# A change to a kernel

A Trainium2 kernel in raw Bass for eight cores. Each change is traced through the code before it is run; then its result is given, and at the end why.

## The inputs

From the reference program:

~~~python
kernel_name = 'mk_macaron_d1_jaxref_1024_a3c2a1'
def setup_inputs(seed: int = 0):
    np.random.seed(seed)
    _w = jnp.asarray
    def _L0_attn_setup():
        import jax, jax.numpy as jnp
        import numpy as np
        import math
        N_HEADS, D_HEAD, D_MODEL = (16, 64, 1024)
        B, S = (4, 2048)
        NEG_MASK = -100000.0
        key = jax.random.key(seed)
        ks = jax.random.split(key, 9)
        bound = math.sqrt(6.0 / (D_MODEL + D_HEAD))
        def w(k):
            return jax.random.uniform(k, (N_HEADS, D_MODEL, D_HEAD), jnp.float32, -bound, bound)
        return {'x': jax.random.normal(ks[0], (B, S, D_MODEL), jnp.float32), 'Q_w': w(ks[1]), 'Q_b': jnp.zeros((N_HEADS, D_HEAD), jnp.float32), 'K_w': w(ks[2]), 'K_b': jnp.zeros((N_HEADS, D_HEAD), jnp.float32), 'V_w': w(ks[3]), 'V_b': jnp.zeros((N_HEADS, D_HEAD), jnp.float32), 'O_w': jax.random.uniform(ks[4], (N_HEADS, D_HEAD, D_MODEL), jnp.float32, -bound, bound), 'O_b': jnp.zeros((D_MODEL,), jnp.float32)}
    _L0_attn_in = _L0_attn_setup()
    def _L0_ffn_setup():
        import jax, jax.numpy as jnp
        import numpy as np
        D_MODEL, D_FF, RANK = (1024, 4096, 256)
        B, S = (4, 4096)
        key = jax.random.key(seed)
        ks = jax.random.split(key, 7)
        return {'x': jax.random.normal(ks[0], (B, S, D_MODEL), dtype=jnp.float32), 'U1': jax.random.normal(ks[1], (D_MODEL, RANK), dtype=jnp.float32) * 0.02, 'V1': jax.random.normal(ks[2], (RANK, D_FF), dtype=jnp.float32) * 0.02, 'b1': jnp.zeros((D_FF,), dtype=jnp.float32), 'U2': jax.random.normal(ks[3], (D_FF, RANK), dtype=jnp.float32) * 0.02, 'V2': jax.random.normal(ks[4], (RANK, D_MODEL), dtype=jnp.float32) * 0.02, 'b2': jnp.zeros((D_MODEL,), dtype=jnp.float32)}
    _L0_ffn_in = _L0_ffn_setup()
    _d = {
        "L0_attn_x": _L0_attn_in["x"],
        "L0_attn_Q_w": _L0_attn_in["Q_w"],
        "L0_attn_Q_b": _L0_attn_in["Q_b"],
        "L0_attn_K_w": _L0_attn_in["K_w"],
        "L0_attn_K_b": _L0_attn_in["K_b"],
        "L0_attn_V_w": _L0_attn_in["V_w"],
        "L0_attn_V_b": _L0_attn_in["V_b"],
        "L0_attn_O_w": _L0_attn_in["O_w"],
        "L0_attn_O_b": _L0_attn_in["O_b"],
        "L0_ffn_U1": _L0_ffn_in["U1"],
        "L0_ffn_V1": _L0_ffn_in["V1"],
        "L0_ffn_b1": _L0_ffn_in["b1"],
        "L0_ffn_U2": _L0_ffn_in["U2"],
        "L0_ffn_V2": _L0_ffn_in["V2"],
        "L0_ffn_b2": _L0_ffn_in["b2"],
    }
    _x0 = _d["L0_attn_x"]
    _d["L0_attn_x"] = jax.random.normal(jax.random.fold_in(jax.random.key(seed), 1), (8, 2048, 1024), dtype=_x0.dtype)
    del _x0
    return _d
~~~

## The kernel

This version passes the check below. Parts that the changes do not touch are left out, as marked.

~~~python
import itertools
import numpy as np
import ml_dtypes
import concourse.bass as bass
import concourse.mybir as mybir
from concourse.bass_utils import run_bass_kernel_spmd
F32 = mybir.dt.float32
BF16 = mybir.dt.bfloat16
AF = mybir.ActivationFunctionType
OP = mybir.AluOpType
AX = mybir.AxisListType
S = 2048
D = 1024
NM = D // 128
NP = 8
# ... lines 16 to 18 left out
TC = 512
NCH = S // TC
EPS = 1e-5
KB = 1024
C_B1, C_B2, C_QB, C_KB, C_OB, NCOL = 0, 32, 40, 48, 56, 64
class Queue:
# ... lines 25 to 28 left out
        self.items = []
        self.passed = {}
    def need(self, *tokens):
        for t in tokens:
            if t is None:
                continue
            if isinstance(t, list):
                self.need(*t)
                continue
            sem, val = t
            if self.passed.get(id(sem), 0) >= val:
                continue
            self.passed[id(sem)] = val
            self.items.append(lambda e, sem=sem, val=val: e.wait_ge(sem, val))
    def do(self, fn):
        self.n += 1
        self.items.append(lambda e, fn=fn: fn(e).then_inc(self.sem, 1))
        return (self.sem, self.n)
    def run(self, fn):
        self.items.append(fn)
# ... lines 49 to 53 left out
class Landing:
    def __init__(self, nc, name):
        self.sem = nc.alloc_semaphore("d_" + name)
        self.n = 0
    def load(self, q, out, src):
        self.n += 16
        q.items.append(lambda e, out=out, src=src: e.dma_start(out, src).then_inc(self.sem, 16))
        return (self.sem, self.n)
def build_nc(debug=()):
# ... lines 63 to 70 left out
    d_wq = dram("wq", [NP, 128, NM, 128])
    d_wk = dram("wk", [NP, 128, NM, 128])
    d_wv = dram("wv", [NP, 128, NM, 128])
# ... lines 74 to 77 left out
    d_cf = dram("cf", [128, 2, 128])
# ... lines 79 to 84 left out
    s_mu = dram("smu", [NCH, TC], F32, "Internal")
    dbg = {n: dram("dbg_" + n, [NCH, 128, NM, TC], kind="ExternalOutput") for n in debug}
    PE, ACT, DVE, POOL, SP = (Queue(nc, n) for n in ("pe", "act", "dve", "pool", "sp"))
# ... lines 88 to 93 left out
    def at(name, shape, dt, off):
        return nc.alloc_sbuf_tensor_at(name, [128] + shape, dt, offset=off)
    R_X, R_YB, R_AT = region(64 * KB), region(32 * KB), region(32 * KB)
    R_V, R_QK, R_PT, R_W = region(24 * KB), region(24 * KB), region(8 * KB), region(16 * KB)
    R_SQ, R_RS, R_VAR = region(8 * KB), region(4 * KB), region(4 * KB)
    R_C = region(5 * KB)
    x = at("x", [NCH, NM, TC], F32, R_X)
    yb = at("yb", [NCH, NM, TC], BF16, R_YB)
    attn = at("attn", [NCH, NP, TC], BF16, R_AT)
    sq = at("sq", [NM, TC], BF16, R_SQ)
    rstd = at("rstd", [2, TC], F32, R_RS)
    var = at("var", [2, TC], F32, R_VAR)
    cbf = at("cb", [4, 128], BF16, R_C)
    sel = at("cfs", [2, 128], F32, R_C + KB)
# ... lines 108 to 113 stand in the diff
    mask = cbf[:, 2:4, :]
    epsc = small[:, 0:1]
    b2h = small[:, 1:9]
    nmax = small[:, 9:17]
    ucol = small[:, 17:21]
    nbias = small[:, 21:25]
# ... lines 120 to 125 stand in the diff
    t_cb = ld_cb.load(SP, cbf[:, :, :], d_cb)
    ld_x = [[Landing(nc, f"x{c}{i}") for i in range(4)] for c in range(NCH)]
    t_x = [[None] * 4 for _ in range(NCH)]
    def load_x(c, i):
        t_x[c][i] = ld_x[c][i].load(SP, x[:, c, 2 * i:2 * i + 2, :], d_x[c, :, 2 * i:2 * i + 2, :])
    t_eps = POOL.do(lambda e: e.memset(epsc, EPS))
    def ln_cast(c, i, xb, x_ready, free=None, q=DVE):
        q.need(x_ready, free)
        return q.do(lambda e: e.tensor_copy(xb[:, 2 * i:2 * i + 2, :], x[:, c, 2 * i:2 * i + 2, :]))
    def ln_square(q, i, src, ready, free, buf):
        o, a = buf[:, 2 * i:2 * i + 2, :], src[:, 2 * i:2 * i + 2, :]
        q.need(ready, free)
        if q is ACT:
            return q.do(lambda e: e.activation(o, a, AF.Square))
        return q.do(lambda e: e.tensor_tensor(o, a, a, OP.mult))
    def ln_sum(b, tiles, ready):
        PE.need(bank_free[b])
        t = None
        for m in range(NM):
            PE.need(ready[m // 2])
            f = lambda e, m=m: e.matmul(ps[:, b, :], ones, tiles[:, m, :], start=(m == 0), stop=(m == NM - 1))
            if m < NM - 1:
                PE.run(f)
            else:
                t = PE.do(f)
        return t
# ... lines 152 to 155 left out
        bank_free[b1] = ACT.do(lambda e: e.activation(rstd[:, slot, :], ps[:, b1, :], AF.Square))
# ... lines 157 to 159 left out
        bank_free[b2] = DVE.do(lambda e: e.tensor_tensor(var[:, slot, :], ps[:, b2, :], rstd[:, slot, :], OP.subtract))
# ... lines 161 to 180 left out
        bank_free[b] = t
# ... lines 182 to 192 left out
        bank_free[b] = None
# ... lines 194 to 223 left out
    def ffn_v2(F, c, m, b):
# ... lines 225 to 229 left out
        if m == NM - 1:
            F["qm_free"][c % 2] = t
        DVE.need(t, F["t_b2"], F["t_xin"][c, m])
        t = DVE.do(lambda e: e.scalar_tensor_tensor(
            x[:, c, m, :], ps[:, b, :], F["b2"][:, m:m + 1], x[:, c, m, :], OP.add, OP.add))
        bank_free[b] = t
        return t
    def new_ffn(**kw):
        F = dict(t_pb={}, t_gelu={}, t_u2={}, t_qm={}, pb_free=[None, None], qm_free=[None, None],
                 rstd0_free=None, t_xin={})
# ... lines 240 to 246 stand in the diff
    stg = at("stg", [NST, 1024], F32, R_V)
# ... lines 248 to 256 stand in the diff
    def stage(src):
        i = st_n[0] % NST
        st_n[0] += 1
        SP.need(st_free[i])
        return i, ld_st[i].load(SP, stg[:, i, :], src)
    u1_st = [stage(d_u1[i].rearrange("p c r -> p (c r)")) for i in range(2)]
    for i in range(4):
        load_x(0, i)
    t_cols = ld_cols.load(SP, cols[:, :], d_cols)
    t_of = ld_of.load(SP, onef[:, :], d_of)
    F1 = new_ffn(b2=b2c, u1=u1b, v1=v1b, u2=u2b, v2=v2b, hb=hb, pb=pb, qm=qm, t_v1=[None] * 8, t_u2w=[None] * 8)
# ... lines 268 to 271 left out
    def cast_v1u2(j):
        i, t = w_in["v1", j]
        DVE.need(t)
        st_free[i] = F1["t_v1"][j] = DVE.do(lambda e, i=i: e.tensor_copy(
            v1b[:, j].rearrange("p a f -> p (a f)"), stg[:, i, :]))
        i, t = w_in["u2", j]
        POOL.need(t)
        st_free[i] = F1["t_u2w"][j] = POOL.do(lambda e, i=i: e.tensor_copy(
            u2b[:, 4 * j:4 * j + 4, :].rearrange("p c r -> p (c r)"), stg[:, i, :]))
# ... lines 281 to 283 left out
    def center_v2():
        F1["t_v2"], F1["t_v2r"] = [], []
        for r in range(2):
            i, t_ld = w_in["v2", r]
            POOL.need(t_ld)
            F1["t_v2r"].append(POOL.do(lambda e, i=i, r=r: e.tensor_copy(v2r[:, r, :], stg[:, i, :])))
            DVE.need(t_ld)
# ... lines 291 to 297 stand in the diff
            st_free[i] = [t, F1["t_v2r"][r]]
            t = DVE.do(lambda e, r=r: e.tensor_copy(rmb[:, r, :], rmc[:, r:r + 1].broadcast_to([128, 128])))
            F1["t_v2"].append(t)
    def center_b2():
        DVE.need(t_b2h)
        t = DVE.do(lambda e: e.tensor_reduce(small[:, 37:38], b2h, AX.X, OP.add))
        PE.need(t, t_of, bank_free[6])
        t = PE.do(lambda e: e.matmul(ps[:, 6, 0:1], onef[:, :], small[:, 37:38], start=True, stop=True))
        DVE.need(t)
        t = DVE.do(lambda e: e.tensor_copy(mb2, ps[:, 6, 0:1]))
        bank_free[6] = t
# ... lines 309 to 313 left out
        u1_cast.append(DVE.do(lambda e, i=i: e.tensor_copy(
            u1b[:, 4 * i:4 * i + 4, :].rearrange("p c r -> p (c r)"), stg[:, u1_st[i][0], :])))
# ... lines 316 to 334 left out
        st_free[u1_st[i][0]] = t
    bank_free[0] = t
# ... lines 337 to 349 left out
    for i in range(4):
        t1 = pair_mm(5, lambda k: ones, xb0, i, cast0[i])
        if i == 3:
            t2 = pair_mm(6, lambda k: ones, sq, i, sq0[i])
        for m in range(2):
            tk[m] = pair_mm((7, 3)[m], lambda k, m=m: u1b[:, k, 128 * m:128 * (m + 1)], xb0, i, F1["t_u1"])
        if i < 3:
            pair_mm(6, lambda k: ones, sq, i, sq0[i])
    sq_free = t2
    t_r = ln_rstd(0, 1, ln_var(0, 5, t1, 6, t2, None))
# ... lines 360 to 367 stand in the diff
    ACT.do(lambda e: e.activation(small[:, 25:26], epsc, AF.Gelu_apprx_tanh))
    for j in range(3):
        load_v1u2(j)
    cast_v1u2(0)
    u1_evict(F1, 0, (7, 3), tk, t_r)
    load_v1u2(3)
    for i in range(2):
        load_x(1, i)
    DVE.need(t_cols)
    t_b2h = DVE.do(lambda e: e.tensor_scalar(b2h, cols[:, C_B2:C_B2 + 8], 0.5, None, OP.mult))
    t_yb = [None] * NCH
    sq1 = at("sq1", [NM, TC], BF16, R_W + 8 * KB)
    def ln1_prep(c, i):
        t = ln_cast(c, i, yb[:, c], t_x[c][i])
        L.setdefault(("c", c), []).append(t)
        L.setdefault(("s", c), []).append(ln_square(DVE, i, yb[:, c], t, L.get("sq1f"), sq1))
    def ln1_stat(c, b1, b2):
        a = ln_sum(b1, yb[:, c], L["c", c])
        b = ln_sum(b2, sq1, L["s", c])
        L["sq1f"] = b
        L["v", c] = ln_var(0, b1, a, b2, b, F1["rstd0_free"])
        keep_mean(c, b1, a)
# ... lines 390 to 396 stand in the diff
        t = PE.do(lambda e: e.matmul(ps[:, b, :], rmb[:, 1, :], qm[:, c % 2, 1, :], start=False, stop=True))
# ... lines 398 to 423 stand in the diff
        t = ln_rstd(lo, hi, [L.get(("v", c + 1)), L.get(("v2", c - 1))])
        if c >= 1:
            L["r2", c - 1] = t
        if c + 1 < NCH:
            tk = u1_chunk(F1, c + 1, banks, yb[:, c + 1], None)
            L["u1", c + 1] = tk
            u1_evict(F1, c + 1, banks, tk, t)
    L["u1", 0] = tk
    extra = {}
    def put(c, s, fn, *args):
        extra.setdefault(NF * c + s, []).append(lambda: fn(*args))
# ... lines 435 to 483 left out
    ld_sc = [Landing(nc, f"sc{i}") for i in range(4)]
    t_sc = []
    def keep_weights():
        SP.need(F1["t_v1"], F1["t_u2w"], F1["t_u1"], F1["t_v2r"])
        t_sc.extend([ld_sc[0].load(SP, s_v1, v1b[:, :, :, :]), ld_sc[1].load(SP, s_u2, u2b[:, :, :]),
                     ld_sc[2].load(SP, s_u1, u1b[:, :, :]), ld_sc[3].load(SP, s_v2, v2r[:, :, :])])
    put(1, 9, keep_weights)
    V = [at(f"V{i}", [16, 2, 192], BF16, R_V + 12 * KB * i) for i in range(2)]
    QZ = [at(f"QZ{i}", [2, S], BF16, R_QK + 12 * KB * i) for i in range(2)]
    KM = [at(f"KM{i}", [S], BF16, R_QK + 12 * KB * i + 8 * KB) for i in range(2)]
    pt = at("pt", [4, 2, TC], BF16, R_PT)
    wqk = at("wqk", [2, NM, 128], BF16, R_W)
# ... lines 496 to 502 stand in the diff
    t_w = {}
    wq_free = [None, None]
    wv_free = [None]
    vslot_free = [None, None]
    t_V = {}
    t_QK = {}
# ... lines 509 to 514 stand in the diff
    def soon(ns, fn):
        agenda.append((now[0] + ns, fn))
    def run_due(upto=None):
        t = now[0] if upto is None else upto
        for a in [a for a in agenda if a[0] <= t]:
            agenda.remove(a)
            a[1]()
    def main_bank():
        ab_n[0] += 1
        return 6 + ab_n[0] % 2
    def side_bank():
        return 6 + (ab_n[0] + 1) % 2
    def w_load(i, src, free=None):
        SP.need(w_stage_free[i], free)
        return ld_w[i].load(SP, wst[:, i], src)
    def w_cast(i, t_ld, dst, free):
# ... lines 531 to 539 stand in the diff
            f = lambda e, k=k: e.matmul(ps[:, b, :], wqk[:, which, k, :], yb[:, ch, k, :],
                                        start=(k == 0), stop=(k == NM - 1))
            if k < NM - 1:
                PE.run(f)
                yield 1
            else:
# ... lines 546 to 557 stand in the diff
                r = slice(64 * h, 64 * h + 64)
                toks.append(DVE.do(lambda e, r=r, h=h: e.tensor_scalar(
                    QZ[s][r, h, csl], ps[r, b, :], cols[r, C_QB + p:C_QB + p + 1], None, OP.add)))
        elif q is ACT:
            toks.append(ACT.do(lambda e: e.activation(
                KM[s][:, csl], ps[:, b, :], AF.Identity, bias=cols[:, C_KB + p:C_KB + p + 1])))
        else:
            toks.append(DVE.do(lambda e: e.tensor_scalar(
# ... lines 566 to 573 stand in the diff
                    tn = DVE.do(lambda e, r=r, h=h: e.tensor_tensor(
                        nsq[r, n, :], QZ[s][r, h, csl], QZ[s][r, h, csl], OP.mult))
            else:
                tn = DVE.do(lambda e: e.tensor_tensor(nsq[:, n, :], KM[s][:, csl], KM[s][:, csl], OP.mult))
            L["n", p, which, ch] = (n, tn)
        if p == 0:
            squares()
# ... lines 581 to 593 stand in the diff
        bank_free[b] = t
        L["m", p] = t
        yield 1
    def bound(p):
        DVE.need(L["m", p])
        t = DVE.do(lambda e: e.tensor_reduce(ucol[:, 0:2], nmax.rearrange("p (a b) -> p a b", a=2), AX.X, OP.max))
        DVE.need(t)
        t = DVE.do(lambda e: e.scalar_tensor_tensor(ucol[:, 2:3], ucol[:, 0:1], 1e-12, ucol[:, 1:2],
                                                    OP.max, OP.mult))
        DVE.need(t)
        t = DVE.do(lambda e: e.tensor_scalar(ucol[:, 2:3], ucol[:, 2:3], 1e-30, None, OP.max))
        L["b", p] = t
    def bound_root(p):
        ACT.need(L["b", p])
        t = ACT.do(lambda e: e.activation(ucol[:, 3:4], ucol[:, 2:3], AF.Ln))
        ACT.need(t)
        L["u", p] = ACT.do(lambda e: e.activation(ucol[:, 3:4], ucol[:, 3:4], AF.Exp, scale=0.5))
    def bound_out(p):
        b = side_bank()
        PE.need(L["u", p], bank_free[b], t_cf)
        for h in range(2):
            f = lambda e, h=h: e.matmul(ps[:, b, h:h + 1], sel[:, h, :], ucol[:, 3:4], start=True, stop=True)
            if h == 0:
                PE.run(f)
            else:
                t = PE.do(f)
        DVE.need(t, L.get(("qkend", p - 2)))
        t = DVE.do(lambda e: e.tensor_copy(nbias[:, 2 * (p % 2):2 * (p % 2) + 2], ps[:, b, 0:2]))
# ... lines 622 to 629 stand in the diff
            for k in range(NM):
                f = lambda e, k=k, kt=kt, o=o: e.matmul(
                    ps[:, b, o:o + 256], yb[:, kt // 4, k, 128 * (kt % 4):128 * (kt % 4 + 1)],
                    wvb[:, k, :], start=(k == 0), stop=(k == NM - 1))
                if k < NM - 1:
                    PE.run(f)
                    if k % 2:
                        yield 1
                else:
                    t = PE.do(f)
                    if kt == kt0:
                        yield 1
        DVE.need(t, vslot_free[gr % 2], t_vb[0])
        dst = V[gr % 2][:, kt0:kt0 + 2, :, :].rearrange("p t a (h d) -> p (t a) h d", h=3)[:, :, 0:3:2, :]
        td = DVE.do(lambda e: e.tensor_tensor(
            dst, ps[:, b, :].rearrange("p (a h d) -> p a h d", a=4, h=2),
            vbr[:, :].rearrange("p (a h d) -> p a h d", a=4, h=2), OP.add))
        t_V[gr, kt0] = t_V[gr, kt0 + 1] = td
        bank_free[b] = td
        if kt0 == 14:
            wv_free[0] = t
        yield 1
    def norm_mid(p, main, which):
        u = 0
        for _ in main:
            yield 1
            u += 1
            if u == 4:
                for w, ch in which:
                    yield from norm(p, w, ch)
    def go(gen):
        for _ in gen:
            pass
    def wqk_load(p, which):
        L["wl", p, which] = w_load(which, (d_wq if which == 0 else d_wk)[p])
    def wqk_cast(p, which):
        t_w["qk"[which], p] = w_cast(which, L["wl", p, which], wqk[:, which], wq_free[which])
    def wv_load(gr, j):
        L["vl", gr, j] = w_load(j, d_wv[2 * gr + j])
    def wv_cast(gr, j):
        t_w.setdefault(("v", gr), []).append(
            w_cast(j, L["vl", gr, j], wvb[:, :, 128 * j:128 * (j + 1)], wv_free[0]))
    t_vb = [None]
    def vb_load(gr):
        SP.need(L.get(("vbuse", gr - 1)))
        ld_vb.load(SP, vbr[:, 0:256], d_vb[0:1, 256 * gr:256 * (gr + 1)].partition_broadcast(128))
# ... lines 676 to 682 stand in the diff
            r = slice(64 - 64 * h, 128 - 64 * h)
# ... lines 684 to 744 stand in the diff
    for p in range(NP):
        for it, (c, h) in enumerate(ORDER7 if p == NP - 1 else ORDER):
            n = 2 * c + 2
            for r in range(n):
                steps.append((p, c, h, r, n, 8 * p + it))
    t_s, t_e, t_av = {}, {}, {}
    LR_free = [L["rstd1_free"], L["rstd1_free"]]
    later = {}
    t_at = {}
    LAG = 3
    def tile_cols(c, kt):
        return max(0, 128 * (kt - 4 * c))
    def qk_step(i):
        p, c, h, r, n, it = steps[i]
# ... lines 759 to 765 stand in the diff
        for j in range(2):
            kt = 2 * r + j
            f = lambda e, j=j, kt=kt: e.matmul(
                ps[:, 2 * sl + j, lo:TC], KM[s][:, 128 * kt:128 * (kt + 1)],
                QZ[s][:, h, TC * c + lo:TC * (c + 1)], start=True, stop=True)
            if j == 0:
                PE.run(f)
            else:
# ... lines 774 to 785 stand in the diff
            v = pt[:, i % 4, :, :].rearrange("p a (b t) -> p (a b) t", t=128)[:, f:f + 6:5, :]
            POOL.need(t_e[i])
            L["pt", i] = POOL.do(lambda e, v=v: e.tensor_tensor(v, v, mask, OP.mult))
        if r == n - 1 and (i + 1 == len(steps) or steps[i + 1][0] != p):
            L["qkend", p] = t_e[i]
            qk_free[s] = t
    def av_step(i):
        p, c, h, r, n, it = steps[i]
        gr, pr = p // 2, p % 2
        b = 4 + it % 2
        if r == 0:
            PE.need(bank_free[b])
        PE.need(L["pt", i], [t_V[gr, 2 * r + j] for j in range(2)], t_one)
        t = None
        for j in range(2):
            kt = 2 * r + j
# ... lines 802 to 810 left out
        t_av[i] = t
# ... lines 812 to 821 left out
        def multiply():
            DVE.need(tn, t_sc)
            td = DVE.do(lambda e: e.tensor_tensor(attn[vr, c, p, :], ps[vr, b, :], LR[q][vr, :], OP.mult))
            bank_free[b] = td
            LR_free[q] = td
            t_at[p, c, h] = td
        if i + 1 < len(steps) and steps[i + 1][4] == 2:
            invert()
            later.setdefault(i + LAG + 1, []).append(multiply)
        else:
            later.setdefault(i + LAG + 1, []).append(invert)
            later.setdefault(i + LAG + 2, []).append(multiply)
# ... lines 834 to 839 stand in the diff
        more = p + 2 < NP
        mains = [(lambda w=w, ch=ch: qk_proj(p + 1, w, ch)) for w in range(2) for ch in range(4)]
        if gr < 4:
            mains += [(lambda kt=kt: v_proj(gr, kt)) for kt in range(8 * (p % 2), 8 * (p % 2) + 8, 2)]
        after = {}
        if new:
            def new_v():
                vb_load(gr)
                for j in range(2):
                    wv_load(gr, j)
            after[-1] = new_v
            after[3] = lambda: [wv_cast(gr, j) for j in range(2)]
        if more:
            after[4] = lambda: wqk_load(p + 2, 0)
# ... lines 854 to 859 stand in the diff
        def one_norm(n):
            nonlocal root_at, bank_at
            if ("n", p + 1, n // 4, n % 4) not in L:
                run_due(1e12)
            yield from norm(p + 1, n // 4, n % 4)
            bank_at = now[0] + 1300
            if n == 7:
                bound(p + 1)
                root_at = now[0] + 2300
        def small(n, u):
            nonlocal root_at
            if pend and now[0] >= max(bank_at, square_at.get(pend[0], 1e12)) and (u <= 5 or n >= 9):
                yield from one_norm(pend.pop(0))
            elif root_at is not None and ("u", p + 1) not in L and now[0] >= root_at:
                bound_root(p + 1)
                root_at += 900
            elif root_at is not None and ("u", p + 1) in L and now[0] >= max(root_at, bank_at) and u <= 5:
                root_at = None
                yield from bound_out(p + 1)
        for n, mk in enumerate(mains):
            u = 0
# ... lines 881 to 887 stand in the diff
                square_at[n] = now[0] + (3800 if n < 4 else 2900)
            if n in after:
                after[n]()
        while pend:
            yield from one_norm(pend.pop(0))
        if ("b", p + 1) in L and ("u", p + 1) not in L:
            bound_root(p + 1)
        if p + 1 not in t_nb:
            yield from bound_out(p + 1)
        if gr < 4 and p % 2:
            L["vbuse", gr] = t_V[gr, 15]
# ... lines 899 to 909 left out
    F2 = new_ffn(b2=b2h, t_b2=t_b2h, u1=u1c, v1=v1c, u2=u2c, v2=v2c, hb=hb2, pb=pb2, qm=qm2)
# ... lines 911 to 940 left out
        bank_free[b] = t
# ... lines 942 to 1022 left out
    win, acc, want, share = None, 0, 0, {}
    def spread(p, first, last, units):
        spare = []
        for k in range(first, last):
            i = 40 * p + k
            r, n = steps[i][3:5]
            act = 580 if r == n - 1 else 1020
            pe = 218 if r == n - 1 else 431
            for d, t in ((0, 600), (1, 620)):
                j = i - LAG - d
                if j >= 0 and steps[j][3] == steps[j][4] - 1:
                    act += t
            if i >= LAG:
                r, n = steps[i - LAG][3:5]
                pe += 218 if r == n - 1 else 380 if r == n - 2 else 431
            spare.append(act - pe)
        lo, hi = -2000.0, 8000.0
        for _ in range(60):
            mid = (lo + hi) / 2
            lo, hi = (mid, hi) if sum(max(0.0, mid + v) for v in spare) < 216.0 * units else (lo, mid)
        f = [max(0.0, hi + v) / 216.0 for v in spare]
        f = [0.5 * f[j] + 0.25 * (f[max(j - 1, 0)] + f[min(j + 1, len(f) - 1)]) for j in range(len(f))]
        return dict(zip(range(first, last), itertools.accumulate(f)))
    def pull(upto):
        nonlocal acc
        while acc < upto:
            got = next(win, None)
            if not got:
                return
            acc += got
            now[0] += 216 * got
            run_due()
    for i in range(len(steps) + LAG + 3):
        if i < len(steps):
            p, c, h, r, n, it = steps[i]
            k = i - 40 * p
            if k == 0:
                if win is not None:
                    pull(10 ** 6)
                if p == NP - 1:
                    L["ybend"] = wq_free
                    L["qk6"] = qk_free[1]
                    L["xb3f", 0] = qk_free[1]
                    L["xb3f", 1] = wos_free
# ... lines 1067 to 1077 stand in the diff
                    t_c0[0] = 1e12
            if (p, k) == (NP - 1, 9):
# ... lines 1080 to 1085 stand in the diff
            pull(10 ** 6)
            for b in range(4):
                bank_free[b] = t_e[len(steps) - 1 - (1 if (len(steps) - 1) % 2 != b // 2 else 0)]
            win, acc = tail7(), 0
        for fn in later.pop(i, []):
            fn()
        tight = False
        if LAG <= i < len(steps) + LAG:
            j = i - LAG
            tight = steps[j][3] == 0 and j > 0 and steps[j - 1][4] == 2 and i < len(steps)
        if tight:
            pull(want)
# ... lines 1098 to 1101 left out
        elif len(steps) <= i < len(steps) + LAG:
            pull((14, 28, 42)[i - len(steps)])
    ACT.do(lambda e: e.activation(small[:, 25:26], epsc, AF.Gelu_apprx_tanh))
    go(win)
    F2["t_v2"] = None
    SP.need(t_av[len(steps) - 1], t_at[7, 3, 1])
    F2["t_v2"] = ld_sc[3].load(SP, v2c[:, :, :], s_v2)
    F2["qm_free"] = [[t_av[len(steps) - 1]], [t_av[len(steps) - 1]]]
    for g in range(-4, 0):
        F2["t_u2"][g] = t_av[len(steps) - 1]
    F2["pb_free"][1] = wos_free
    ld_out = Landing(nc, "out")
    mu2 = at("mu2", [2, TC], F32, R_V + 20 * KB)
    ld_mu2 = [Landing(nc, f"mu2{i}") for i in range(2)]
    t_mu2 = {}
    def mean_load(c):
        SP.need(L["mud", 2], L["mud", 3], t_av[len(steps) - 1], [F2["t_xin"][c - 2, m] for m in range(NM)] if c >= 2 else None)
        t_mu2[c] = ld_mu2[c % 2].load(SP, mu2[:, c % 2, :], s_mu[c:c + 1, :].partition_broadcast(128))
    def mean_in(c, m):
        POOL.need(t_mu2[c], L["c3", c][m // 2], t_x2[c][m])
        F2["t_xin"][c, m] = POOL.do(lambda e: e.tensor_tensor(
            x[:, c, m, :], x[:, c, m, :], mu2[:, c % 2, :], OP.add))
    def out_tile(c, m, b):
        t = ffn_v2(F2, c, m, b)
        SP.need(t)
        ld_out.load(SP, d_out[c, :, m, :], x[:, c, m, :])
    def f2_stat(c, b1, b2):
        a = ln_sum(b1, xb3[c % 2], L["c3", c])
        b = ln_sum(b2, sq, L["s3", c])
        L["sq3f"] = b
        L["v3", c] = ln_var(0, b1, a, b2, b, F2["rstd0_free"])
# ... lines 1133 to 1154 left out
    SP.need((ld_out.sem, ld_out.n))
# ... lines 1156 to 1200 left out
~~~

## The check

Each version is built for the chip and then run in the instruction-level simulator with its race detector on. The run must end, and the outputs must be finite and agree with the reference within bounds. A version can fail by a data race, a semaphore race, a deadlock, NaN or inf, wrong values, a read of memory that it has not written, or a refusal by the build. The simulator fills memory that was never written with NaN and refuses most reads of bytes that still belong to an earlier tile.

## Change 1, to the kernel above

~~~diff
--- before.py
+++ after.py
@@ -108,6 +108,7 @@
     cols = at("cols", [NCOL], F32, R_C + 2 * KB)
     small = at("small", [40], F32, R_C + 2 * KB + 256)
     onef = at("onef", [128], F32, R_C + 2 * KB + 448)
+    small2 = at("small2", [16], F32, R_C + 2 * KB + 960)
     vbr = at("vbr", [512], F32, R_C + 3 * KB)
     ones = cbf[:, 0, :]
     blk2 = cbf[:, 1, :]
@@ -120,6 +121,9 @@
     b2c = small[:, 26:34]
     mb2 = small[:, 34:35]
     rmc = small[:, 35:37]
+    nb0 = small2[:, 0:8]
+    uc0 = small2[:, 8:12]
+    km0 = small2[:, 12:16]
     ps = nc.alloc_psum_tensor("ps", [128, 8, 512], F32)
     bank_free = {b: None for b in range(8)}
     ld_cb, ld_cf, ld_of, ld_cols, ld_vb = (Landing(nc, n) for n in ("cb", "cf", "of", "cols", "vb"))
@@ -240,7 +244,7 @@
         F.update(kw)
         return F
     u1b = at("u1b", [NM, RK], BF16, R_PT)
-    v2b = at("v2b", [2, D], BF16, R_PT + 4 * KB)
+    v2b = at("v2b", [2, D], BF16, R_V + 16 * KB)
     v1b = at("v1b", [8, 2, 512], BF16, R_AT)
     u2b = at("u2b", [NF, RK], BF16, R_AT + 16 * KB)
     NST = 6
@@ -248,9 +252,11 @@
     hb = at("hb", [4, TC], BF16, R_QK)
     pb = at("pb", [2, 2, TC], BF16, R_QK + 4 * KB)
     qm = at("qm", [2, 2, TC], BF16, R_QK + 8 * KB)
-    mu = at("mu", [2, TC], F32, R_QK + 20 * KB)
+    mu01 = at("mu01", [2, TC], F32, R_QK + 20 * KB)
+    mu23 = at("mu23", [2, TC], F32, R_V + 20 * KB)
+    mu = [mu01[:, 0, :], mu01[:, 1, :], mu23[:, 0, :], mu23[:, 1, :]]
     v2r = at("v2r", [2, D], BF16, R_W)
-    rmb = at("rmb", [2, 128], BF16, R_V + 23 * KB)
+    rmb = at("rmb", [2, 128], BF16, R_V + 15 * KB)
     ld_st = [Landing(nc, f"st{i}") for i in range(NST)]
     st_free = [None] * NST
     st_n = [0]
@@ -291,7 +297,7 @@
             t = DVE.do(lambda e, i=i, r=r: e.tensor_reduce(rmc[:, r:r + 1], stg[:, i, :], AX.X, OP.add))
             DVE.need(t)
             t = DVE.do(lambda e, r=r: e.tensor_scalar(rmc[:, r:r + 1], rmc[:, r:r + 1], 1.0 / D, None, OP.mult))
-            DVE.need(t, st_free[5])
+            DVE.need(t, st_free[3], st_free[4])
             t = DVE.do(lambda e, i=i, r=r: e.tensor_scalar(
                 v2b[:, r, :], stg[:, i, :], rmc[:, r:r + 1], None, OP.subtract))
             F1["t_v2"].append(t)
@@ -360,8 +366,8 @@
     t_mu = {}
     ld_mu = [Landing(nc, f"mu{i}") for i in range(2)]
     def keep_mean(c, b, tok):
-        DVE.need(tok, L.get(("mud", c - 2)))
-        t_mu[c] = DVE.do(lambda e: e.tensor_copy(mu[:, c % 2, :], ps[:, b, :]))
+        DVE.need(tok, st_free[5] if c >= 2 else None)
+        t_mu[c] = DVE.do(lambda e: e.tensor_copy(mu[c], ps[:, b, :]))
         bank_free[b] = [bank_free[b], t_mu[c]]
     L = {"sqf": sq_free, ("c", 0): cast0}
     keep_mean(0, 5, t1)
@@ -390,7 +396,7 @@
     def x_center(c, m):
         POOL.need(t_mu[c], L["c", c][m // 2])
         F1["t_xin"][c, m] = POOL.do(lambda e: e.tensor_tensor(
-            x[:, c, m, :], x[:, c, m, :], mu[:, c % 2, :], OP.subtract))
+            x[:, c, m, :], x[:, c, m, :], mu[c], OP.subtract))
     def mean_out(c, b):
         PE.need(F1["t_qm"][c], F1["t_v2"], bank_free[b])
         PE.run(lambda e: e.matmul(ps[:, b, :], rmb[:, 0, :], qm[:, c % 2, 0, :], start=True, stop=False))
@@ -398,26 +404,32 @@
         F1["qm_free"][c % 2] = t
         DVE.need(t, F1["t_b2"], [F1["t_xin"][c, m] for m in range(NM)])
         t = DVE.do(lambda e: e.scalar_tensor_tensor(
-            mu[0:1, c % 2, :], ps[0:1, b, :], mb2[0:1, :], mu[0:1, c % 2, :], OP.add, OP.add))
+            mu[c][0:1], ps[0:1, b, :], mb2[0:1, :], mu[c][0:1], OP.add, OP.add))
         bank_free[b] = t
         SP.need(t)
-        L["mud", c] = ld_mu[c % 2].load(SP, s_mu[c:c + 1, :], mu[0:1, c % 2, :])
+        L["mud", c] = ld_mu[c % 2].load(SP, s_mu[c:c + 1, :], mu[c][0:1])
     def ln2_tile(c, m, b):
         t = ffn_v2(F1, c, m, b)
         if m % 2:
-            q = ACT if c == NCH - 1 else POOL
-            L.setdefault(("s2", c), []).append(ln_square(q, m // 2, x[:, c], t, L["sqf"], sq))
+            def square():
+                q = ACT if c == NCH - 1 else POOL
+                L.setdefault(("s2", c), []).append(ln_square(q, m // 2, x[:, c], t, L["sqf"], sq))
+            if c == NCH - 1:
+                soon(1500, square)
+            else:
+                square()
     def ln2_stat(c, b):
         L["sqf"] = t = ln_sum(b, sq, L["s2", c])
         DVE.need(t, L.get("rstd1_free"))
         bank_free[b] = L["v2", c] = DVE.do(lambda e: e.tensor_copy(var[:, 1, :], ps[:, b, :]))
-    def ln2_scale(c, m, q=DVE):
+    def ln2_scale(c, m, q=DVE, slot=1):
         q.need(L["r2", c], L["u1", c])
-        t = q.do(lambda e: e.tensor_tensor(yb[:, c, m, :], x[:, c, m, :], rstd[:, 1, :], OP.mult))
+        t = q.do(lambda e: e.tensor_tensor(yb[:, c, m, :], x[:, c, m, :], rstd[:, slot, :], OP.mult))
         L.setdefault(("y", c), []).append(t)
         if m == NM - 1:
             t_yb[c] = L["y", c]
-            L["rstd1_free"] = L["y", c]
+            if slot == 1:
+                L["rstd1_free"] = L["y", c]
     def f1_break(c, banks):
         lo = 0 if c + 1 < NCH else 1
         hi = 2 if c >= 1 else 1
@@ -496,7 +508,7 @@
     wvb = at("wvb", [NM, 256], BF16, R_W + 4 * KB)
     wst = at("wst", [2, NM, 128], F32, R_W + 8 * KB)
     nsq_a = at("nsq_a", [8, TC], BF16, R_SQ)
-    nsq_b = at("nsq_b", [4, TC], BF16, R_PT)
+    nsq_b = at("nsq_b", [3, TC], BF16, R_V + 12 * KB)
     LR = [at("LR0", [TC], F32, R_RS + 2 * KB), at("LR1", [TC], F32, R_VAR + 2 * KB)]
     ld_w = [Landing(nc, f"w{i}") for i in range(2)]
     w_stage_free = [None, None]
@@ -509,6 +521,8 @@
     qk_free = [None, None]
     t_nb = {}
     nsq_free = [t_sc] * 8
+    nsqb_free = [None] * 3
+    nsqb_n = [0]
     ab_n = [0]
     now = [0.0]
     agenda = []
@@ -531,9 +545,9 @@
         POOL.need(t_ld, free)
         w_stage_free[i] = POOL.do(lambda e: e.tensor_copy(dst, wst[:, i]))
         return w_stage_free[i]
-    def qk_proj(p, which, ch, q=DVE):
+    def qk_proj(p, which, ch, q=DVE, b=None):
         s = (p + 1) % 2
-        b = main_bank()
+        b = main_bank() if b is None else b
         PE.need(t_w["qk"[which], p], t_yb[ch], bank_free[b])
         t = None
         for k in range(NM):
@@ -546,12 +560,16 @@
                 t = PE.do(f)
         if ch == NCH - 1:
             wq_free[which] = t
-        n = 4 * which + ch if p else 2 * (ch % 2) + which
-        nsq = nsq_b if p == 0 else nsq_a
+        if p == 0:
+            n = nsqb_n[0] % 3
+            nsqb_n[0] += 1
+        else:
+            n = 4 * which + ch
+        nsq, nfree = (nsq_b, nsqb_free) if p == 0 else (nsq_a, nsq_free)
         csl = slice(TC * ch, TC * (ch + 1))
         q.need(t, qk_free[s], t_cols)
         if p == 0 and which == 1:
-            q.need(L["mud", 2 if ch < 2 else 3])
+            q.need(L["mud", 0 if ch < 2 else 1])
         toks = []
         if which == 0:
             for h in range(2):
@@ -566,8 +584,9 @@
                 KM[s][:, csl], ps[:, b, :], cols[:, C_KB + p:C_KB + p + 1], None, OP.add)))
         bank_free[b] = toks[-1]
         t_QK.setdefault(p, []).extend(toks)
+        t_QK[p, which, ch] = toks
         def squares():
-            DVE.need(toks, nsq_free[n])
+            DVE.need(toks, nfree[n] if p or nfree[n] else st_free[3])
             if which == 0:
                 for h in range(2):
                     r = slice(64 * h, 64 * h + 64)
@@ -581,13 +600,13 @@
         else:
             soon(1300, squares)
         yield 1
-    def norm(p, which, ch):
+    def norm(p, which, ch, b=None):
         n, tn = L["n", p, which, ch]
-        nsq = nsq_b if p == 0 else nsq_a
-        b = side_bank()
+        nsq, nfree = (nsq_b, nsqb_free) if p == 0 else (nsq_a, nsq_free)
+        b = side_bank() if b is None else b
         PE.need(tn, bank_free[b])
         t = PE.do(lambda e: e.matmul(ps[:, b, :], blk2, nsq[:, n, :], start=True, stop=True))
-        nsq_free[n] = t
+        nfree[n] = t
         DVE.need(t)
         j = 4 * which + ch
         t = DVE.do(lambda e: e.tensor_reduce(nmax[:, j:j + 1], ps[:, b, :], AX.X, OP.max))
@@ -622,8 +641,47 @@
         bank_free[b] = t
         t_nb[p] = t
         yield 1
-    def v_proj(gr, kt0):
-        b = main_bank()
+    def bound0(cs):
+        for c in cs:
+            kc = km0[:, c:c + 1]
+            DVE.need(L["m", 0])
+            if c == 0:
+                t = DVE.do(lambda e: e.tensor_copy(kc, nmax[:, 4:5]))
+            else:
+                t = DVE.do(lambda e, c=c, kc=kc: e.tensor_tensor(kc, km0[:, c - 1:c], nmax[:, 4 + c:5 + c], OP.max))
+            DVE.need(t)
+            t = DVE.do(lambda e, c=c, kc=kc: e.scalar_tensor_tensor(
+                uc0[:, c:c + 1], nmax[:, c:c + 1], 1e-12, kc, OP.max, OP.mult))
+        DVE.need(t)
+        v = uc0[:, cs[0]:cs[-1] + 1]
+        L["b0", cs[0]] = DVE.do(lambda e: e.tensor_scalar(v, v, 1e-30, None, OP.max))
+    def bound0_root(cs):
+        v = uc0[:, cs[0]:cs[-1] + 1]
+        ACT.need(L["b0", cs[0]])
+        t = ACT.do(lambda e: e.activation(v, v, AF.Ln))
+        ACT.need(t)
+        L["u0", cs[0]] = ACT.do(lambda e: e.activation(v, v, AF.Exp, scale=0.5))
+    def bound0_out(cs):
+        b, n = side_bank(), len(cs)
+        v = uc0[:, cs[0]:cs[-1] + 1]
+        PE.need(L["u0", cs[0]], bank_free[b], t_cf)
+        for h in range(2):
+            f = lambda e, h=h: e.matmul(ps[:, b, n * h:n * h + n], sel[:, h, :], v, start=True, stop=True)
+            if h == 0:
+                PE.run(f)
+            else:
+                t = PE.do(f)
+        DVE.need(t)
+        t = DVE.do(lambda e: e.tensor_copy(
+            nb0.rearrange("p (h c) -> p h c", h=2)[:, :, cs[0]:cs[-1] + 1],
+            ps[:, b, 0:2 * n].rearrange("p (h c) -> p h c", h=2)))
+        bank_free[b] = t
+        for c in cs:
+            t_nb0[c] = t
+        yield 1
+    t_nb0 = {}
+    def v_proj(gr, kt0, b=None):
+        b = main_bank() if b is None else b
         PE.need(t_w["v", gr], t_yb[kt0 // 4], bank_free[b])
         for kt in (kt0, kt0 + 1):
             o = 256 * (kt - kt0)
@@ -676,7 +734,7 @@
         t_vb[0] = ld_vb.load(SP, vbr[:, 256:512], d_vb[0:1, 256 * gr:256 * (gr + 1)].partition_broadcast(128))
     t_one, t_z = [], []
     def v_ones(i):
-        POOL.need(st_free, L.get(("rmb", i)))
+        POOL.need(st_free, L.get(("v1f", i)))
         t_one.append(POOL.do(lambda e: e.memset(V[i][:, :, :, 64:128], 1.0)))
     def q_zeros(i):
         for h in range(2):
@@ -684,61 +742,102 @@
             POOL.need(POOL.drained())
             t_z.append(POOL.do(lambda e, h=h, r=r: e.memset(QZ[i][r, h, :], 0.0)))
         POOL.need(POOL.drained())
-    def first_loads():
+    first = [(d_wq, 0, wqk[:, 0]), (d_wk, 0, wqk[:, 1]), (d_wv, 0, wvb[:, :, 0:128]), (d_wv, 1, wvb[:, :, 128:256])]
+    t_first = {}
+    def first_load(n):
+        i = n % 3
+        SP.need(st_free[i])
+        t_first[n] = ld_st[i].load(SP, stg[:, i, :], first[n][0][first[n][1]].rearrange("p a f -> p (a f)"))
+    def first_cast(n):
+        i = n % 3
+        POOL.need(t_first[n], t_sc)
+        dst = first[n][2]
+        st_free[i] = POOL.do(lambda e: e.tensor_copy(dst, stg[:, i, :].rearrange("p (a f) -> p a f", a=NM)))
+        if n < 2:
+            t_w["qk"[n], 0] = st_free[i]
+        else:
+            t_w.setdefault(("v", 0), []).append(st_free[i])
+    def first_stage():
         w_stage_free[0] = w_stage_free[1] = L["sq1f"]
         for w in range(2):
-            wqk_load(0, w)
-        vb_load(0)
+            wqk_load(1, w)
     t_cf = []
-    put(1, 20, v_ones, 0)
-    put(2, 20, q_zeros, 1)
-    put(3, 1, first_loads)
-    put(3, 1, lambda: t_cf.append(ld_cf.load(SP, sel[:, :, :], d_cf)))
-    for w in range(2):
-        put(3, 6 + w, wqk_cast, 0, w)
-    for j in range(2):
-        put(3, 10, wv_load, 0, j)
-        put(3, 17, wv_cast, 0, j)
-    put(3, 23, lambda: [go(v_proj(0, kt)) for kt in (0, 2)])
-    put(3, 24, lambda: [wqk_load(1, w) for w in range(2)])
+    for n in range(3):
+        put(1, 10, first_load, n)
+    put(1, 12, vb_load, 0)
+    put(1, 12, lambda: t_cf.append(ld_cf.load(SP, sel[:, :, :], d_cf)))
+    for n in range(4):
+        put(2, n, first_cast, n)
+        if n == 0:
+            put(2, 0, first_load, 3)
+    put(2, 4, v_ones, 0)
+    put(2, 5, q_zeros, 1)
+    put(2, 22, first_stage)
+    put(2, 18, lambda: go(qk_proj(0, 0, 0, b=5)))
+    put(2, 25, lambda: go(qk_proj(0, 1, 0, b=7)))
+    put(2, 27, lambda: go(norm(0, 0, 0, 5)))
+    put(2, 28, lambda: go(norm(0, 1, 0, 6)))
+    put(2, 29, lambda: go(v_proj(0, 0, 7)))
+    put(2, 31, lambda: go(v_proj(0, 2, 5)))
+    put(3, 16, lambda: go(qk_proj(0, 0, 1, b=5)))
+    put(3, 19, lambda: go(qk_proj(0, 1, 1, b=6)))
+    put(3, 21, lambda: go(norm(0, 0, 1, 7)))
+    put(3, 23, lambda: go(v_proj(0, 4, 5)))
+    put(3, 24, lambda: go(v_proj(0, 6, 7)))
+    put(3, 25, lambda: go(norm(0, 1, 1, 6)))
+    put(3, 27, bound0, (0, 1))
     vslot_free = [t_one, t_one]
     stream(F1, NCH)
-    qk_free[1] = t_z[:2]
     POOL.need(F1["t_u2"][127], F1["t_gelu"][127])
     q_zeros(0)
-    go(qk_proj(0, 0, 0))
-    for m in range(NM):
-        ln2_tile(3, m, (5, 3, 4, 0, 1, 2)[m % 6])
-    mean_out(3, 5)
-    L["rmb", 1] = F1["qm_free"][1]
-    for kt in (4, 6):
-        go(v_proj(0, kt))
-    go(qk_proj(0, 1, 0, ACT))
-    L["sqf"] = t = ln_sum(3, sq, L["s2", 3])
-    ACT.need(t, t_eps, L["rstd1_free"])
-    bank_free[3] = t = ACT.do(lambda e: e.activation(var[:, 1, :], ps[:, 3, :], AF.Ln, bias=epsc))
-    ACT.need(t)
-    L["r2", 3] = ACT.do(lambda e: e.activation(rstd[:, 1, :], var[:, 1, :], AF.Exp, scale=-0.5))
-    go(norm_mid(0, qk_proj(0, 0, 1), [(0, 0)]))
-    for m in range(NM):
-        ln2_scale(3, m, POOL if m % 2 else DVE)
-    go(norm_mid(0, qk_proj(0, 1, 1, ACT), [(1, 0)]))
-    go(norm_mid(0, qk_proj(0, 0, 2), [(0, 1)]))
-    go(norm_mid(0, qk_proj(0, 1, 2, ACT), [(1, 1)]))
-    go(norm_mid(0, v_proj(0, 8), [(0, 2)]))
-    go(v_proj(0, 10))
-    go(norm_mid(0, qk_proj(0, 0, 3), [(1, 2)]))
-    wqk_cast(1, 0)
-    go(qk_proj(0, 1, 3, ACT))
-    wqk_cast(1, 1)
-    v_ones(1)
-    go(norm_mid(0, v_proj(0, 12), [(0, 3)]))
-    go(norm_mid(0, v_proj(0, 14), [(1, 3)]))
-    bound(0)
-    bound_root(0)
-    L["vbuse", 0] = t_V[0, 15]
-    go(bound_out(0))
-    qk_free[0] = t_z[2:]
+    for b in range(3):
+        bank_free[b] = [F1["t_gelu"][g] for g in range(125, 128) if g % 3 == b]
+    bound0_root((0, 1))
+    def bridge():
+        yield from bound0_out((0, 1))
+        for m in range(NM):
+            ln2_tile(3, m, main_bank())
+            yield 1
+            yield 1
+        mean_out(3, main_bank())
+        L["v1f", 1] = [F1["qm_free"][1], L["mud", 2], L["mud", 3]]
+        qk_free[0] = [t_z[2:], F1["qm_free"][1]]
+        yield 1
+        yield 1
+        yield from qk_proj(0, 0, 2)
+        yield from qk_proj(0, 1, 2, ACT)
+        if len(L["s2", 3]) < 4:
+            run_due(1e12)
+        b = main_bank()
+        L["sqf"] = t = ln_sum(b, sq, L["s2", 3])
+        def root():
+            ACT.need(t, t_eps, F1["rstd0_free"])
+            bank_free[b] = tl = ACT.do(lambda e: e.activation(var[:, 0, :], ps[:, b, :], AF.Ln, bias=epsc))
+            ACT.need(tl)
+            L["r2", 3] = ACT.do(lambda e: e.activation(rstd[:, 0, :], var[:, 0, :], AF.Exp, scale=-0.5))
+            for m in range(NM):
+                ln2_scale(3, m, POOL if m % 2 else DVE, 0)
+        for m in range(NM):
+            yield 1
+        root()
+        yield from norm_mid(0, v_proj(0, 8), [(0, 2)])
+        yield from norm_mid(0, v_proj(0, 10), [(1, 2)])
+        bound0((2,))
+        soon(1500, lambda: bound0_root((2,)))
+        yield from qk_proj(0, 0, 3)
+        wqk_cast(1, 0)
+        if ("u0", 2) not in L:
+            run_due(1e12)
+        yield from bound0_out((2,))
+        yield from qk_proj(0, 1, 3, ACT)
+        wqk_cast(1, 1)
+        yield from norm_mid(0, v_proj(0, 12), [(0, 3)])
+        yield from norm_mid(0, v_proj(0, 14), [(1, 3)])
+        bound0((3,))
+        soon(1500, lambda: bound0_root((3,)))
+        L["vbuse", 0] = t_V[0, 15]
+        L["v1f", 1].append(nsqb_free)
+        v_ones(1)
     ORDER = [(0, 0), (1, 0), (0, 1), (1, 1), (2, 0), (2, 1), (3, 0), (3, 1)]
     ORDER7 = [(0, 0), (0, 1), (1, 0), (1, 1), (2, 0), (2, 1), (3, 0), (3, 1)]
     steps = []
@@ -759,7 +858,9 @@
         s = (p + 1) % 2
         lo = 256 if r == n - 1 else 0
         sl = i % 2
-        PE.need(t_e.get(i - 2), t_QK[p])
+        if p == 0:
+            PE.need(t_z, t_QK[0, 0, c], [t_QK[0, 1, j] for j in range(c + 1)])
+        PE.need(t_e.get(i - 2), t_QK[p] if p else None)
         if i < 2:
             PE.need(bank_free[2 * sl], bank_free[2 * sl + 1])
         t = None
@@ -774,12 +875,13 @@
                 t = PE.do(f)
         now[0] += 218 if r == n - 1 else 431
         t_s[i] = t
-        ACT.need(t, t_av.get(i - 4), t_nb[p])
+        ACT.need(t, t_av.get(i - 4), t_nb[p] if p else t_nb0[c])
+        bias = nbias[:, 2 * (p % 2) + h:2 * (p % 2) + h + 1] if p else nb0[:, 4 * h + c:4 * h + c + 1]
         if i < 4:
             ACT.need(t_sc)
         t_e[i] = ACT.do(lambda e: e.activation(
             pt[:, i % 4, :, lo:TC], ps[:, 2 * sl:2 * sl + 2, lo:TC], AF.Exp,
-            bias=nbias[:, 2 * (p % 2) + h:2 * (p % 2) + h + 1], scale=0.125))
+            bias=bias, scale=0.125))
         L["pt", i] = t_e[i]
         if r >= n - 2:
             f = 0 if r == n - 2 else 2
@@ -834,6 +936,10 @@
         if i + 1 == len(steps) or steps[i + 1][0] != p:
             if p % 2:
                 vslot_free[gr % 2] = [t]
+    def bound0_last():
+        if ("u0", 3) not in L:
+            run_due(1e12)
+        yield from bound0_out((3,))
     def window(p):
         gr = p // 2 + 1
         new = p % 2 == 0 and gr < 4
@@ -854,6 +960,8 @@
             after[6] = lambda: wqk_cast(p + 2, 0)
             after[8] = lambda: wqk_load(p + 2, 1)
             after[10] = lambda: wqk_cast(p + 2, 1)
+        if p == 0:
+            yield from bridge()
         if -1 in after:
             after[-1]()
         pend, square_at, bank_at, root_at = list(range(8)), {}, 0.0, None
@@ -881,7 +989,9 @@
             for _ in mk():
                 yield 1
                 u += 1
-                if u < 8:
+                if p == 0 and n == 0 and u == 7:
+                    yield from bound0_last()
+                elif u < 8:
                     yield from small(n, u)
             bank_at = now[0] + (2300 if n < 4 else 1500)
             if n < 8:
@@ -1067,11 +1177,12 @@
                 win = window(p) if p < NP - 1 else window7()
                 acc = 0
                 if p == 0:
-                    share = spread(p, 4, 39, 96 + 9)
+                    share = {k: 6.0 * (k + 1) for k in range(12)}
+                    share.update({k: 72 + v for k, v in spread(p, 12, 37, 24 + 96 + 9).items()})
                 elif p < NP - 2:
-                    share = spread(p, 0, 39, 96 + 9)
+                    share = spread(p, 0, 37, 96 + 9)
                 elif p == NP - 2:
-                    share = spread(p, 0, 37, 64 + 9 + 3)
+                    share = spread(p, 0, 35, 64 + 9)
                 else:
                     share = {k: min(14, 1.8 * k) for k in range(9)}
                     share.update({k: 14 + v for k, v in spread(p, 9, 40, 210).items()})
@@ -1080,6 +1191,8 @@
                 t_c0[0] = 0.0
             if (p, k) in hooks:
                 hooks[p, k]()
+            while p == 0 and c not in t_nb0:
+                pull(acc + 1)
             qk_step(i)
             want = share.get(k, 0)
         elif i == len(steps):
~~~

### Trace

1. Hunks in diff order.
 - `small2` (16 F32) is added in R_C, with views `nb0`, `uc0`, `km0`.
 - `v2b` moves to R_V+16K, `rmb` to R_V+15K, and `nsq_b` becomes 3 slots at R_V+12K.
 - `mu` becomes four rows: `mu01` at R_QK+20K and `mu23` at R_V+20K.
 - `center_v2` waits on `st_free[3]` and `st_free[4]`.
 - `keep_mean` drops its wait on `("mud", c - 2)`. `x_center` and `mean_out` index `mu[c]`.
 - Chunk 3 squares are deferred by `soon`, and `ln2_scale` gains a slot.
 - `qk_proj`, `norm` and `v_proj` take a bank, and `nsqb_free` rotates by three.
 - The K projection waits on mud 0 or 1 instead of 2 or 3.
 - `bound0*`, `first_load`, `first_cast`, new `put` steps and `bridge` replace the serial section.
 - `qk_step` waits per chunk for p=0, and the shares change.

2. R_C bytes. `cols` is 2048..2304, `small` 2304..2464, `onef` 2496..3008, `small2` 3008..3072, `vbr` from 3072. Nothing overlaps.

3. R_V bytes. Stage slot i is 4i..4i+4 KB. `nsq_b` is 12..15 and `rmb` is 15..15.5 (slot 3), `v2b` is 16..20 (slot 4), `mu23` is 20..24 (slot 5). V[0] is 0..12 and V[1] is 12..24. Do stale stage reads survive under `v2b` or `rmb`? `DVE.need(t, st_free[3], st_free[4])` names the last casts, if center_v2 is traced after the last v1/u2 cast. That placement is in a left-out part. `mu23` is written after `st_free[5]`.

4. V[1] against its tenants. `v_ones(1)` waits for `st_free`, the mean_out(3) matmul (`qm_free[1]`), mud 2, mud 3 and `nsqb_free`. The mud tokens cover the x_center reads, because mean_out waits on every `t_xin`. V data writes wait on `t_one`, which holds that memset by then. This closes.

5. The `nsq_b` rotation: q0→0, k0→1, q1→2, k1→0, q2→1, k2→2, q3→0, k3→1. Before k1 reuses slot 0, norm q0 ran at (2,27). Before q2 takes 1, norm k0 ran at (2,28). Before k2 takes 2, norm q1 ran at (3,21). Before q3 takes 0, norm k1 ran at (3,25). Before k3 takes 1, norm q2 ran beside v_proj 8. Each write waits for `nfree[n]`, the first ones for `st_free[3]`.

6. First weights. `first_load` 0..2 goes to slots 0..2 after `st_free`; load 3 follows cast 0 and waits on its token. The casts wait on `t_sc`, so `v2r` has been read. `first_stage` overlays `sq1` with `wst` and waits on `sq1f`. It needs chunk 3's statistics traced by (2,22), which lies in left-out lines. In `bridge`, `wqk_cast(1, 0)` follows qk_proj(0,0,3), which sets `wq_free[0]`, and likewise for 1.

7. Are the bounds right? For cs=(0,1): km0[0]=nmax[4], km0[1]=max(km0[0], nmax[5]), uc0[c]=max(nmax[c],1e-12)*km0[c]. Query chunk c meets key chunks 0..c, so a prefix maximum is sufficient. `nb0` is indexed 4h+c; the copy takes PSUM columns n*h+j into (h, cs[0]+j), and ACT reads `4 * h + c`. The two `start=True` matmuls share a bank but each is complete alone. The Trainium skill's PSUM page says that the flag clears bits and leaves data. Dependent DVE and ACT steps have waits.

8. QZ and KM for p=0. QZ[1] zeros and values use opposite halves, and `qk_step` waits on `t_z`, the q chunk and all k chunks 0..c. KM[1] chunks 0 and 1 cover mu row 0 (20..22K), and chunks 2 and 3 cover row 1 (22..24K). The waits on mud 0 and mud 1 match the bytes. KM[0] over `qm` is protected by `qk_free[0]`, set after mean_out(3).

9. Deferred squares. `L["sqf"]` is unchanged until `ln_sum`. Sixteen and more yields of 216 ns exceed 1500 ns for the first ones, and `run_due(1e12)` forces the remainder. `nsq_a` over `sq` is written only after qk_proj(1) matmuls, later than `ln_sum` on PE.

10. The removed wait: what else did `L.get(("mud", c - 2))` do? `ld_mu` still has two Landings, picked by `ld_mu[c % 2]`. DMA 0 and DMA 2 share a semaphore, with targets 16 and 32; DMA 1 and DMA 3 share the other. Formerly DVE waited for mud 1 ≥ 16 before keep_mean(3), which preceded mean_out(3) and so DMA 3. Both DMAs were thereby ordered.

11. The even pair now. qk_proj(0,1,0) at (2,25) has `q=DVE` and waits on mud 0. Chunk 2's mean_out needs chunk 2's `t_qm`. If, as in the chunk 3 case, it comes after that chunk's stream, its DVE add sits behind the wait on the same DVE queue, and SP issues DMA 2 after the add. That pair looks ordered.

12. The odd pair. qk_proj(0,1,1) at (3,19) has ch=1 and waits for mud 0, not mud 1. The printed first consumer of mud 1 is `q.need(L["mud", 0 if ch < 2 else 1])` with ch=2, in `bridge`: `qk_proj(0, 1, 2, ACT)`. That call is after `mean_out(3, main_bank())`. mean_out(3) emits a DVE add waiting on PE, `t_b2` and the x_center tokens, then `SP.need(t)` and DMA 3 on `ld_mu[1]`. None of those tokens follows DMA 1's completion: x_center(3) waits on `t_mu[3]`, whose keep_mean waits only on the PE sum and `st_free[5]`.

13. So DMA 3's +16 may be in flight beside DMA 1's +16 when ACT waits for ≥16. Values: DMA 1 alone gives 16; a mixture of both also gives 16, and after both it is 32. Does SP's queue order settle it? No. The Trainium skill's DMA page states that two DMAs in flight on one semaphore can satisfy a wait with the later one's early engine completions, and that completion is not FIFO per issuing engine. After ACT passes, it writes KM[1] at 22..24K, the bytes of mu row 1 from which DMA 1 reads.

14. Could another wait order it? SP waits with mud 2 and 3 occur only in `mean_load`, at the end. Pool's wait is for mud 3 (32), after issue. Left-out lines formerly did not need a mud 1 wait, and none is printed.

15. Banks. `bank_free[0..2]` gets the last gelus. Main and side banks alternate between 6 and 7, and each use waits. The pending `root` holds its bank through eight yields with no other user of it. No cycle appears: `bound0_out` for chunk 3 is forced by the `t_nb0` pull loop.

16. Weighing. Layout, bounds and rotation hold. The remaining fault is structural: the semaphore of `ld_mu[1]` has two unordered DMA increments while ACT waits for the first. It depends on no timing in the happens-before sense, so a race detector should meet it at ACT's wait. The forecast is a semaphore race, with some doubt from left-out lines that might order it.

Verdict before the run: it fails with a semaphore race (chance of passing: 24 in 100).

### Result

The version read memory that it had not written, or went out of bounds.

~~~text
RuntimeError: Attempt to read data for sbuf tensor small2_54 (id: 17) accessed memory that's uninitialized
~~~

## Trying a fix

The message says that an instruction read bytes of `small2` that nothing had written; `small2_54` and id 17 name that tensor. Queues run their lambdas after tracing. In `bound0`, with cs=(0,1), `lambda e: e.tensor_copy(kc, nmax[:, 4:5])` does not bind `kc`, while its sibling binds `kc=kc`. When the copy runs, `kc` is already `km0[:, 1:2]`, column 13 of `small2`. Column 12, `km0[:, 0:1]`, is never written. The c=0 `scalar_tensor_tensor`, which bound that column, reads it first; the c=1 maximum would read it too. The change's new `bound0` brought this, and step 7 took the copy as bound. A repair has to fix the destination at trace time, so the default argument belongs on that lambda. The other printed new lambdas bind loop values or use locals that are not reassigned.

~~~diff
--- before.py
+++ after.py
@@ -647,5 +647,5 @@
             DVE.need(L["m", 0])
             if c == 0:
-                t = DVE.do(lambda e: e.tensor_copy(kc, nmax[:, 4:5]))
+                t = DVE.do(lambda e, kc=kc: e.tensor_copy(kc, nmax[:, 4:5]))
             else:
                 t = DVE.do(lambda e, c=c, kc=kc: e.tensor_tensor(kc, km0[:, c - 1:c], nmax[:, 4 + c:5 + c], OP.max))
~~~

The copy now writes `km0[:, 0:1]`, and `DVE.need(t)` orders it before both readers, so every column of `km0` and `uc0` is written before use. No bytes, tokens or waits are added. The remaining risk is a second fault that this one may have hidden: steps 12 and 13 find that nothing printed orders DMA 3 on `ld_mu[1]` after DMA 1 or after ACT's wait for 16. That weighs heavily, so a pass is somewhat less likely than not. Chance of passing: 40 in 100.

The patched version failed with a semaphore race.

~~~text
SemaphoreRace: Activation (I-5870) waits for semaphore $133 d_mu1 >= 16, which can be met by SP (I-174) (incremented it to 16) and also by SP (I-181) (incremented it to 32): on hardware the wait may pass after either.
~~~

### A second try, on top of the first

The first cause held and its fault is gone; the one it hid now shows, found by steps 12 and 13. `d_mu1` is the semaphore of `ld_mu[1]`. Activation (I-5870) waits for 16, the `L["mud", 1]` that `qk_proj(0, 1, 2, ACT)` needs. SP (I-174) brings 16, so it is DMA 1; SP (I-181) brings 32, so it is DMA 3, issued by `mean_out(3, ...)` traced before that wait. `keep_mean(3)` used to wait for mud 1; the change dropped that wait. DMA 3's increment must come after either the wait or DMA 1's increments. Making SP wait for mud c - 2 directly before the load gives the latter, covers the even pair too, and leaves `keep_mean` free.

~~~diff
--- before.py
+++ after.py
@@ -408,4 +408,5 @@
         bank_free[b] = t
         SP.need(t)
+        SP.need(L.get(("mud", c - 2)))
         L["mud", c] = ld_mu[c % 2].load(SP, s_mu[c:c + 1, :], mu[c][0:1])
     def ln2_tile(c, m, b):
~~~

SP now passes `d_mu1` at 16 before it issues DMA 3, so the increment to 32 follows every increment that ACT's wait counts; DMA 2 follows DMA 0 likewise. For c of 0 or 1, `L.get` gives None and adds nothing. The awaited DMAs stand earlier on SP and need nothing later, so no cycle arises, and no bytes move. What remains is a third fault, likely in the bridge's waits or in left-out lines. Chance of passing: 72 in 100.

The patched version passed the check.

The run confirms that both reports are gone; the patched version was not run on a chip. The patch cures both faults. SP now stands until DMA c - 2 has finished before it issues DMA c. For the even pair, which step 11 finds likely ordered already, that wait may be redundant; the call of mean_out for chunk 2 stands in left-out lines. No run tested the second hunk alone.

## Why change 1 failed

Python looks a closure's name up when the function is called, and `Queue.do` only stores it. Before the change, `bound` had no rebound view.

For the semaphore, a DMA increment that a wait for at least a count leaves out must be ordered after the wait or after the DMA increments it counted; the old `keep_mean` wait gave the latter.

By the code, a chip would take leftover SBUF bytes into the bound of chunk 0 and, through the prefix maximum, into those of chunks 1 to 3, and so into the Exp bias; the size of that error was not measured.

The trace in hindsight. Step 7 went wrong. It states "km0[0]=nmax[4]" from the formula and assumed that the stored function keeps the `kc` of its own trip. Replaying cs=(0, 1) would have shown the column unwritten. Step 2 checked that `small2` fits, but no step listed who writes each column before its first read. Step 16's "Layout, bounds and rotation hold" is false for that reason.

`put(3, 27, bound0, (0, 1))` puts the bad read inside the stream, before `bridge` emits mean_out(3), so the read comes before DMA 3 and ACT's wait of steps 12 and 13.

That second fault was real: the first try's run reported it as soon as the read was mended, and step 10 had already found the removed wait. The verdict named a true fault, but not the one that the check met first.

To carry over. When a change adds a loop that queues lambdas for later replay, check that each lambda binds every name that it uses and that is reassigned before the replay, output views included, and name the replayed writer of each new scratch column before its first read. When a change removes a wait, look for what else that wait ordered: here, the next DMA on the same semaphore.
